# Chunked linear attention block followed by a tile-routed feed-forward layer

A Trainium2 kernel in raw Bass, and a series of changes to it. Each change is traced through the code, then its result is given.

The kernel walks eight steps of 512 tokens (two sequences, four groups each): a layer norm, transposes, a Gelu hidden product, the q, k and v products, and causal attention in 128-token chunks with a running state in `s_ps`. TensorE works in PSUM banks such as `ring[0]` to `ring[2]`, `sc_ps` and `w_ps`. To keep precision, ScalarE rounds operands to float32r, VectorE computes the remainder, and `mm3` sums three products of the two parts. The attention output is normalised and added to `xres`, most rows go to `sorted_rows` in DRAM grouped by tile, and they are read back as slots and pairs for the tile feed-forward products. Each engine runs its own instruction stream, and named counting semaphores such as `fill`, `xnT_lo`, `xb_hi` and `o_cen` order the streams.

## The inputs

The reference program's inputs, by name, type and shape:

~~~text
L0_attn_x: float32 [2, 2048, 256]
L0_attn_W1q: float32 [256, 256]
L0_attn_b1q: float32 [256]
L0_attn_W2q: float32 [256, 256]
L0_attn_b2q: float32 [256]
L0_attn_W1k: float32 [256, 256]
L0_attn_b1k: float32 [256]
L0_attn_W2k: float32 [256, 256]
L0_attn_b2k: float32 [256]
L0_attn_W1v: float32 [256, 256]
L0_attn_b1v: float32 [256]
L0_attn_W2v: float32 [256, 256]
L0_attn_b2v: float32 [256]
L0_attn_ln_w: float32 [256]
L0_attn_ln_b: float32 [256]
L0_ffn_tile_sigs: float32 [8, 32]
L0_ffn_W: float32 [8, 256, 256]
L0_ffn_b: float32 [8, 256]
~~~

## The kernel

This version passes the check below. Parts that the changes do not touch are left out, as marked.

~~~python
from contextlib import ExitStack
import concourse.bass as bass
from concourse import mybir
F32 = mybir.dt.float32
F32R = mybir.dt.float32r
I32 = mybir.dt.int32
ALU = mybir.AluOpType
ACT = mybir.ActivationFunctionType
AX_X = mybir.AxisListType.X
P = 128
NB = 2
T = 2048
C = 256
KC = C // P
GT = 512
CH = GT // P
PER = T // GT
STEPS = NB * PER
LAST = STEPS - 1
NT = 8
DP = 32
EPS = 1e-5
INV_SCALE = float((C * 512) ** -0.5)
NJ = T // P
SHIFT, RSTD, PLACE = C, C + 1, C + 2
ROW = C + 16
DENSE = 2
SLOTS = NB * NJ - DENSE + NT - 1
FIRST = (STEPS - 2) * CH - NT + 1
EARLY = (STEPS - 1) * CH - NT + 1
AMID, INNER, MIDDLE, LATER = 1, 5, 8, 10
CLASSES = PER
NOWHERE = 2 * NB * T
FILLS = 14
WARM = (16, 2, 4)
SPLIT = ((0, 0), (0, 1), (1, 0))
Q, K, V = range(3)
SPLITS = PER * CH - 1
XR = 3
SIGNED, MATCHED, SLOTTED, ROUTED = 3, 9, 34, 41
NEAREST = float(3 << 22)
BELOW = 255 / 512
PARTS = 6
def mk_seq_kernel(nc, x, w1, w2, bias_cols, rows3, sigs2, ffn_w, ffn_b, pe, out):
    sorted_rows = nc.dram_tensor("sorted_rows", [SLOTS * P, ROW], F32, kind="Internal").ap()
# ... lines 46 to 48 left out
    with ExitStack() as ctx:
        def sb(name, shape, dt=F32):
            return ctx.enter_context(nc.sbuf_tensor(name, shape, dt))
        def ps(name):
            return ctx.enter_context(nc.psum_tensor(name, [P, 512], F32))
        def sem(name):
            return ctx.enter_context(nc.semaphore(name))
# ... lines 56 to 70 left out
        xt = [reads.enter_context(nc.sbuf_tensor(f"xt{i}", [P, CH, C], F32)) for i in range(2)]
        reads.close()
        XB = 4
# ... lines 74 to 132 left out
        aggr_first = sem("aggr_first")
        var_first = sem("var_first")
        rstd_first = sem("rstd_first")
        xn_half = sem("xn_half")
        var1 = sem("var1")
        rstd1 = sem("rstd1")
        shift1 = sem("shift1")
        xn_done = sem("xn_done")
        res_done = sem("res_done")
        fill = sem("fill")
        xnT_hi = sem("xnT_hi")
        xnT_lo = sem("xnT_lo")
        gelu = sem("gelu")
        h_hi = sem("h_hi")
        h_lo_dve = sem("h_lo_dve")
        q_hi = sem("q_hi")
        q_lo = sem("q_lo")
        eye_set = sem("eye_set")
        k_hi = sem("k_hi")
        k_lo = sem("k_lo")
        v_sum = sem("v_sum")
        v_hi = sem("v_hi")
        v_lo = sem("v_lo")
        ktok_hi = sem("ktok_hi")
        ktok_lo = sem("ktok_lo")
# ... lines 158 to 234 left out
        hT = attention.enter_context(nc.sbuf_tensor("hT", [P, 6, 2, GT], F32R))
        peT = hT[0:2 * DP, 4:6].rearrange("p m a n -> p (m a n)")
        attention.close()
        H_ROWS = 6 * GT // ROW
        T_ROWS = 12 * GT // ROW
        ALL_ROWS = H_ROWS + T_ROWS
        REUSED = SLOTS - ALL_ROWS
        in_hT = sb("slot_rows", [P, T_ROWS, ROW])
        def row_buf(n):
            i = n % ALL_ROWS
            if i < H_ROWS:
                return in_h32[:, i * ROW:i * ROW + ROW]
            return in_hT[:, i - H_ROWS]
        LOADS = 8
        PAIRS = (SLOTS - AMID) // 2
        assert AMID + 2 * PAIRS == SLOTS
        def place(m):
            return m if m < LATER else LATER if m == PAIRS else m + 1
        def pair_t(p):
            if p < MIDDLE:
                return sc_ps if p < INNER else ring[1]
            return [ring[0], sc_ps, ring[1]][(p - MIDDLE) % 3]
        def pair_y(m):
            return w_ps if m < MIDDLE else [ring[2], w_ps, s_ps][(m - MIDDLE) % 3]
# ... lines 259 to 263 left out
                return xb_all[:, at:at + 2].rearrange("p r a n -> p (r a n)")[:, a * GT:a * GT + GT]
            if m % XB < 2:
                return xnT[:, m % XB].rearrange("p k n -> p (k n)")[:, a * GT:a * GT + GT]
            return xb_all[:, m % XB * 2 - 4:m % XB * 2 - 2].rearrange("p r a n -> p (r a n)")[:, a * GT:a * GT + GT]
        def pair_rows(m):
            i = (AMID + 2 * m) % ALL_ROWS
            if i + 2 <= H_ROWS:
                return in_h32[:, i * ROW:i * ROW + 2 * ROW].rearrange("p (b d) -> p b d", b=2)
            if i >= H_ROWS and i + 2 <= ALL_ROWS:
                return in_hT[:, i - H_ROWS:i - H_ROWS + 2, :]
            return None
        kept = [sc_ps, w_ps, ring[2], sc_ps]
        def q_chunk(k, c):
            return [q_eye[:, k, c, 0, :], q_low[:, k, c, :]]
        def q_from(k, j):
            return [q_eye[:, k, j:CH, 0, :], q_low[:, k, j:CH, :]]
        off_at = [0, 3 * P, 5 * P]
        sc_off = ktok[:, :, :, :].rearrange("p a c d -> p a (c d)")
        sc_bank = [sc_ps[:, 0:4 * P], ring[2][:, 0:3 * P], ring[0][:, 0:2 * P], ring[0][:, 2 * P:3 * P]]
        last_o = [o_ps[0], o_ps[1], s_ps, o_ps[0]]
        def dense_rows(e):
            return xres[LAST % XR][:, CH - DENSE + e, :]
        rconst = sem("rconst")
        tiles_in = sem("tiles_in")
        rv = sem("rv")
# ... lines 289 to 308 left out
        def alone(eng, gate):
            eng.sem_inc(gate, 1)
        def cols(c):
            return slice(c * P, (c + 1) * P)
        def splits_before(s, c):
            return SPLITS * (s // PER) + CH * (s % PER) + c
        def has_state(s, c):
            return s % PER > 0 or c > 0
        def tiles_turned(s):
            return min(s, 3) + max(0, min(s - 3, 1)) * 2 + max(0, s - 4)
        def state_kept(s, c):
            return s != LAST and (s % PER < PER - 1 or c < CH - 1)
        def sent_before(s):
            return [16 * (CH * len(range(i, s, XR)) - (DENSE if s > LAST and i == LAST % XR else 0))
                    for i in range(XR)]
        @block.sync
        def _(sp):
            def load_x(s):
                sp.dma_start(xt[s % 2][:, :, :], x_gbp[s // PER, s % PER]).then_inc(x_in[s % 2], 16)
            ffn_v = ffn_w.rearrange("t (k p) d -> p t k d", p=P)
            def load_tile(t):
                if t < 2:
                    sp.wait_ge(w_lo, 5)
                else:
                    sp.wait_ge(wf_t, t - 1)
                sp.dma_start(tile_stage[t % 2], ffn_v[:, t]).then_inc(tile_in[t % 2], 16)
# ... lines 335 to 358 left out
            def load_slot(n):
                if n >= LOADS:
                    sp.wait_ge(slot_in[n % LOADS], 16 * (n // LOADS))
                sp.dma_start(row_buf(n), slot_rows[n]).then_inc(slot_in[n % LOADS], 16)
            def rows_there(s):
                for i in range(XR):
                    sp.wait_ge(row_out[i], sent_before(s)[i])
# ... lines 366 to 369 left out
            rows_there(LAST - 1)
            sp.wait_ge(fill, FILLS * LAST + 10)
            for n in range(H_ROWS, SLOTS):
                if n == FIRST:
                    sp.wait_ge(fill, FILLS * LAST + 14)
                    rows_there(LAST)
                if n == EARLY:
# ... lines 377 to 388 left out
        def _(te):
            def mm3(o, lhs, rhs, start=True, stop=True, check=False):
                n = len(lhs)
                for k in range(n):
                    for i, (a, c) in enumerate(SPLIT):
                        last = te.matmul(o, lhs[k][a], rhs[k][c], start=start and k == 0 and i == 0,
                                         stop=stop and k == n - 1 and i == 2, skip_group_check=check)
                return last
            def wpair(m, k, n0, n1):
                return [w_sp[:, m, a, k, n0:n1] for a in range(2)]
            def kept_busy(n):
                for i in range(n):
                    te.matmul(ring[2][:, :], warm_r[:, 0:P], warm_r[:, :], start=True, stop=True)
            def first_transposes():
                te.wait_ge(xn_half, 1)
                for k in range(KC):
                    for c in range(2):
                        te.transpose(ring[k][:, cols(c)], xn[:, c, cols(k)], ident[:, :])
                kept_busy(WARM[1])
                te.wait_ge(xn_done, 1)
                for k in range(KC):
                    for c in range(2, CH):
                        last = te.transpose(ring[k][:, cols(c)], xn[:, c, cols(k)], ident[:, :])
                    last.then_inc(fill, 1)
            def front_transposes(s):
                te.wait_ge(xn_done, s + 1)
                te.wait_ge(v_sum, 2 * s)
                for k in range(KC):
                    for c in range(CH):
                        last = te.transpose(ring[k][:, cols(c)], xn[:, c, cols(k)], ident[:, :])
                    last.then_inc(fill, 1)
            tiles = []
            def tile_number():
                n = len(tiles)
                if n < SLOTS:
                    if n == 0:
                        te.wait_ge(tiles_in, 16)
                    tiles.append(te.value_load(tile_i[0:1, n:n + 1], min_val=0, max_val=(NT - 1) * C))
            def bank_free(s, m):
                te.wait_ge(h_lo_dve, PARTS * s + m + 1)
            def front_h(s, ms, first):
                for m in ms:
                    if 4 <= s < 8:
                        tile_number()
                        tile_number()
                    if m >= 3:
                        bank_free(s, m - 3)
                    elif m == 0 and s:
                        te.wait_ge(sc_mask, CH * s - 1)
                    if first and m == 0:
                        te.wait_ge(w1q_lo, 1)
                    elif first and m % 2 == 0:
                        te.wait_ge(w_lo, m // 2)
                    for k in range(KC):
                        if m == 0:
                            te.wait_ge(xnT_lo, 2 * s + 1 + k)
                        last = mm3(ring[(2 + m) % 3][:, :], [wpair(m // 2, k, m % 2 * P, m % 2 * P + P)],
                                   [[xnT[:, a, k, :] for a in range(2)]], start=k == 0, stop=k == KC - 1)
                    last.then_inc(fill, 1)
            def rests_made(s, which):
                te.wait_ge(h_lo_dve, PARTS * s + 2 * which + 2)
            def front_qk(s, which, first):
                rests_made(s, which)
                if first:
                    te.wait_ge(w_lo, 3 + which)
                for j in (2 * which, 2 * which + 1):
                    if j < 3:
                        bank_free(s, 3 + j)
                    else:
                        te.wait_ge(q_lo, 2 * s + 1)
                    mm3(ring[(8 + j) % 3][:, :], [wpair(3 + which, k, j % 2 * P, j % 2 * P + P) for k in range(KC)],
                        [[hT[:, 2 * which + k, a, :] for a in range(2)] for k in range(KC)]).then_inc(fill, 1)
            def front_v(s, first):
                rests_made(s, 2)
                if first:
                    te.wait_ge(w_lo, 5)
                for j in range(2):
# ... lines 466 to 469 left out
                    for c in (2 * j, 2 * j + 1):
                        last = mm3(ring[j][:, c % 2 * C:c % 2 * C + C],
                                   [[hT[:, 4 + k, a, cols(c)] for a in range(2)] for k in range(KC)],
                                   [wpair(5, k, 0, C) for k in range(KC)])
                    last.then_inc(fill, 1)
            def front_scores(s):
                te.wait_ge(q_lo, 2 * s + 2)
# ... lines 477 to 494 left out
            def back_chunk(s, c):
                back_state(s, c)
                back_scores(s, c)
# ... lines 498 to 518 left out
            def back_scores(s, c):
                if c == 0:
                    te.wait_ge(sc_lo, s + 1)
                mm3(o_ps[c % 2][:, 0:C], [[scT[:, a, cols(c)] for a in range(2)]],
                    [[vtok[:, a, c, :] for a in range(2)]], start=not has_state(s, c)).then_inc(o_ready, 1)
# ... lines 524 to 532 left out
            def route_scores():
                te.wait_ge(rv, SIGNED)
                te.wait_ge(table_in, 16)
                for j in range(NJ):
                    last = te.matmul(sc_ps[:, j * NT:j * NT + NT], peT[:, cols(j)], sgn_r[:, :],
                                     start=True, stop=True)
                last.then_inc(rp, 1)
            def route_counts():
                te.wait_ge(rv, MATCHED)
                te.wait_ge(rconst, 5)
                oh = onehot[:, :, :].rearrange("p t j -> p (t j)")
                te.matmul(sc_ps[:, 128:256], lower[:, :], oh, start=True, stop=True)
                te.matmul(sc_ps[:, 256:384], ones[:, :], oh, start=True, stop=True).then_inc(rp, 1)
            te.wait_ge(warm_set, 1)
            kept_busy(WARM[0])
            te.wait_ge(consts, 2)
            first_transposes()
            kept_busy(WARM[2])
            front_h(0, range(4), True)
            route_scores()
            front_h(0, (4, 5), True)
            front_qk(0, 0, True)
            front_qk(0, 1, True)
            route_counts()
            front_v(0, True)
            te.wait_ge(rv, MATCHED + 1)
            front_scores(0)
            def dense_products(e, g):
                i = NT // 2 * e + g
                if i == 0:
                    te.wait_ge(xb_lo, AMID + LATER + 1)
                if i < 2:
                    te.wait_ge(o_cen, CH * STEPS)
                else:
                    te.wait_ge(dense_done, 2 * (i - 1))
# ... lines 568 to 570 left out
            def last_scores(j):
                if j == 1:
                    te.wait_ge(q_lo, 2 * STEPS)
                    te.wait_ge(k_lo, 2 * STEPS)
                    te.wait_ge(sc_lo, LAST)
                elif j == 0:
                    te.wait_ge(xb_lo, AMID + INNER)
                elif j == 2:
                    te.wait_ge(v_sum, 2 * STEPS - 1)
                last = mm3(sc_bank[j].rearrange("p (c n) -> p c n", n=P),
                           [[kT[:, a, k, cols(j)] for a in range(2)] for k in range(KC)],
# ... lines 582 to 594 left out
            def last_out(c):
                if c == 0:
                    te.wait_ge(v_lo, 2 * STEPS)
                    te.wait_ge(off_lo, 3)
                    te.wait_ge(sc_lo, STEPS)
                pairs = []
                for j in range(c):
# ... lines 602 to 606 left out
            def slot_transposes(n):
                te.wait_ge(xnb_done, n + 1)
                te.wait_ge(ones_set, 1)
                te.wait_ge(sc_lo, LAST)
                for k in range(KC):
                    last = te.transpose(sc_ps[:, cols(k)], xn[:, n % CH, cols(k)], ident[:, :])
                last.then_inc(xb_t, 1)
            def slot_products(n):
                te.wait_ge(xb_lo, n + 1)
                te.wait_ge(wf_lo, NT)
                mm3(w_ps[:, 0:C], [[xb_all[:, n % XB, a, cols(k)] for a in range(2)] for k in range(KC)],
                    [[wf[:, a, k, bass.ds(tiles[n], C)] for a in range(2)] for k in range(KC)]).then_inc(y_ps, 1)
# ... lines 619 to 749 left out
            for g in range(1, NT // 2):
                dense_products(1, g)
        @block.scalar
        def _(act):
            act.dma_start(sig_in[:, :], sigs2).then_inc(sigs_in, 16)
            act.dma_start(b_cols[:, :, :].rearrange("p a k -> p (a k)"), bias_cols).then_inc(cols_in, 16)
            act.wait_ge(consts, 3)
            nc.scalar.activation(warm[:, :], half[:, 0:1], ACT.Gelu)
            def xnT_rounded(s):
                for k in range(KC):
                    act.wait_ge(fill, FILLS * s + 1 + k)
                    nc.scalar.copy(xnT[:, 0, k, :], ring[k][:, :]).then_inc(xnT_hi, 1)
            def hidden(s, m):
                act.wait_ge(fill, FILLS * s + 3 + m)
                full = ring[(2 + m) % 3][:, :]
                nc.scalar.activation(full, ring[(2 + m) % 3][:, :], ACT.Gelu,
                                     bias=b1c[:, m // 2, m % 2:m % 2 + 1]).then_inc(gelu, 1)
                act.wait_ge(gelu, 6 * s + m + 1)
                nc.scalar.copy(hT[:, m, 0, :], full).then_inc(h_hi, 1)
            def q_rounded(s, j):
                if j == 0:
                    act.wait_ge(o_ready, CH * s)
                act.wait_ge(fill, FILLS * s + 9 + j)
                nc.scalar.activation(q_eye[:, j, :, 0, :], ring[(8 + j) % 3][:, :].rearrange("p (c n) -> p c n", c=CH),
                                     ACT.Identity,
                                     bias=b2c[:, Q, j:j + 1]).then_inc(q_hi, 1)
            def k_rounded(s, j):
                act.wait_ge(fill, FILLS * s + 11 + j)
                nc.scalar.activation(kT[:, 0, j, :], ring[(10 + j) % 3][:, :], ACT.Identity,
                                     bias=b2c[:, K, j:j + 1]).then_inc(k_hi, 1)
            def v_rounded(s, j):
                act.wait_ge(v_sum, 2 * s + 1 + j)
                nc.scalar.copy(vtok[:, 0, 2 * j:2 * j + 2, :], v32[:, 2 * j:2 * j + 2, :]).then_inc(v_hi, 1)
            def scores_rounded(s):
                if s < LAST:
                    act.wait_ge(sc_mask, CH * s + CH)
                else:
                    act.wait_ge(diagonal, CH - 1)
                nc.scalar.copy(scT[:, 0, :], sc32[:, :]).then_inc(sc_hi, 1)
            def ktok_rounded(s, c):
                act.wait_ge(scores, CH * s + c + 1)
                nc.scalar.copy(ktok[:, 0, c, :], kept[c][:, P:P + C]).then_inc(ktok_hi, 1)
            def state_rounded(s, c):
                if state_kept(s, c):
                    act.wait_ge(s_ready, splits_before(s, c) + 1)
                    nc.scalar.copy(state[:, 0, :], s_ps[:, :]).then_inc(s_hi, 1)
            def out_squared(s, c):
                i = CH * s + c
                act.wait_ge(o_cen, i + 1)
                if s:
                    act.wait_ge(o_sq, i + 1 - CH)
                    act.wait_ge(var2, s)
                nc.scalar.activation(o_junk[:, c, :], o_ps[c % 2][:, 0:C], ACT.Square, accum_out=sq2[:, c:c + 1]
                                     ).then_inc(o_sq, 1)
            def lead_norm(s, cs):
                if cs[0] == 0:
                    act.wait_ge(shift1, s)
                    act.wait_ge(fill, FILLS * (s - 1) + 2)
                for c in cs:
                    last = nc.scalar.activation(xn[:, c, :], xt[s % 2][:, c, :], ACT.Identity, bias=sh1[:, c:c + 1],
                                                scale=rs1[:, c:c + 1])
                if cs[-1] == CH - 1:
                    last.then_inc(xn_done, 1)
            def tile_rounded(t):
                act.wait_ge(wf_t, t + 1)
                nc.scalar.copy(wf[:, 0, :, t * C:t * C + C], w_ps[:, :].rearrange("p (k n) -> p k n", k=KC)
                               ).then_inc(wf_hi, 1)
            act.wait_ge(w_in[0], 16)
            nc.scalar.copy(w_sp[:, 0, 0, :, :], w_stage[:, 0, :, :]).then_inc(w1q_hi, 1)
            xnT_rounded(0)
            act.wait_ge(cols_in, 16)
            for m in range(6):
                if m == 4:
                    act.wait_ge(rp, 1)
                hidden(0, m)
            act.wait_ge(blank_set, 2)
            act.dma_start(sorted_rows.rearrange("(n p) d -> p n d", p=P),
                          blank[:, :].unsqueeze(1).broadcast_to([P, SLOTS, ROW])).then_inc(blank_in, 16)
            q_rounded(0, 0)
            lead_norm(1, (0,))
            q_rounded(0, 1)
            lead_norm(1, (1,))
# ... lines 832 to 840 left out
            def row_norm(n, at):
                if n < SLOTS:
                    act.wait_ge(slot_in[n % LOADS], 16 * (n // LOADS) + 16)
                else:
                    act.wait_ge(shift3, STEPS + 1)
                r = row_buf(n) if n < SLOTS else dense_rows(n - SLOTS)
                nc.scalar.activation(xn[:, at % CH, 0:C - 1], r[:, 0:C - 1], ACT.Identity, bias=r[:, SHIFT:SHIFT + 1],
                                     scale=r[:, RSTD:RSTD + 1]).then_inc(xnb_done, 1)
            def slot_norm(n):
                act.wait_ge(fill, FILLS * LAST + 2)
                row_norm(n, n)
            def pair_norm(m):
                p = place(m)
                if p >= 2:
                    act.wait_ge(xb_t, AMID + p - 1)
                elif p == 1:
                    act.wait_ge(xb_t, AMID)
                for h in range(2):
                    row_norm(AMID + 2 * m + h, AMID + 2 * p + h)
            def pair_rounded(m):
                p = place(m)
                act.wait_ge(xb_t, AMID + p + 1)
                if 0 < m < MIDDLE:
                    act.wait_ge(y_ps, m)
                elif MIDDLE <= m < MIDDLE + 2:
                    act.wait_ge(fill, FILLS * LAST + 8)
                elif MIDDLE <= m < MIDDLE + XB:
                    act.wait_ge(y_ps, AMID + MIDDLE)
                elif 0 < m < PAIRS:
                    act.wait_ge(y_ps, AMID + m - XB + 1)
                nc.scalar.copy(pair_xb(m, 0), pair_t(p)[:, :]).then_inc(xb_hi, 1)
            def slot_rounded(n):
                act.wait_ge(xb_t, n + 1)
                act.wait_ge(res_done, STEPS)
                nc.scalar.copy(xb_all[:, n % XB, 0, :], sc_ps[:, 0:C]).then_inc(xb_hi, 1)
            def last_rounded(j):
                act.wait_ge(diagonal, (2, 1, 3)[j])
                w = (CH - 1 - j) * P
                nc.scalar.copy(sc_off[:, 0, off_at[j]:off_at[j] + w], sc_bank[j][:, P:P + w]).then_inc(off_hi, 1)
            for s in range(LAST - 1):
                xnT_rounded(s + 1)
                scores_rounded(s)
                state_rounded(s, 0)
                hidden(s + 1, 0)
                hidden(s + 1, 1)
                out_squared(s, 0)
                state_rounded(s, 1)
                hidden(s + 1, 2)
                hidden(s + 1, 3)
                out_squared(s, 1)
                state_rounded(s, 2)
                if s == 3:
# ... lines 893 to 938 left out
            pair_norm(2)
            out_squared(s, 2)
            out_squared(s, 3)
            pair_rounded(2)
            q_rounded(LAST, 0)
            state_rounded(s, 3)
            q_rounded(LAST, 1)
            pair_norm(3)
            pair_rounded(3)
            k_rounded(LAST, 0)
            k_rounded(LAST, 1)
            pair_norm(4)
            pair_rounded(4)
            v_rounded(LAST, 0)
            v_rounded(LAST, 1)
            last_rounded(1)
            last_rounded(0)
            pair_norm(5)
            last_rounded(2)
            scores_rounded(LAST)
            pair_rounded(5)
            pair_norm(6)
            pair_rounded(6)
            pair_norm(7)
            pair_rounded(7)
# ... lines 964 to 976 left out
        def _(dve):
            def first_half(h):
                dve.wait_ge(x_in[0] if h else x_half, 16)
                for c in (2 * h, 2 * h + 1):
                    nc.vector.bn_stats(st1[:, c, :], xt[0][:, c, :]).then_inc(stat1, 1)
# ... lines 982 to 987 left out
                these = slice(2 * h, 2 * h + 2)
                nc.vector.tensor_scalar(ve1[:, these], mv1[:, these, 1], EPS, None, ALU.add).then_inc(var_first, 1)
            def first_norm(h):
                dve.wait_ge(rstd_first, h + 1)
                for c in (2 * h, 2 * h + 1):
                    last = nc.vector.tensor_scalar(xn[:, c, :], xt[0][:, c, :], mv1[:, c, 0:1], rs1[:, c:c + 1],
                                                   ALU.subtract, ALU.mult)
                last.then_inc(xn_done if h else xn_half, 1)
            def lead_stat(s):
                dve.wait_ge(x_in[s % 2], 16 * (s // 2 + 1))
                for c in range(CH):
                    nc.vector.bn_stats(st1[:, c, :], xt[s % 2][:, c, :]).then_inc(stat1, 1)
            def lead_var(s):
                dve.wait_ge(stat1, CH * s + CH)
                alone(dve, gate_dve)
                if s > 1:
                    dve.wait_ge(shift1, s - 1)
                for c in range(CH):
                    last = nc.vector.bn_aggr(mv1[:, c, :], st1[:, c, :])
                last.then_inc(aggr1, 1)
            def xnT_rest(s):
                for k in range(KC):
                    dve.wait_ge(xnT_hi, 2 * s + 1 + k)
                    nc.vector.tensor_tensor(xnT[:, 1, k, :], ring[k][:, :], xnT[:, 0, k, :].bitcast(F32),
                                            ALU.subtract).then_inc(xnT_lo, 1)
            def h_rest(s, m):
                dve.wait_ge(h_hi, 6 * s + m + 1)
                nc.vector.tensor_tensor(hT[:, m, 1, :], ring[(2 + m) % 3][:, :], hT[:, m, 0, :].bitcast(F32),
                                        ALU.subtract).then_inc(h_lo_dve, 1)
            def q_rest(s, js=(0, 1)):
                for j in js:
                    dve.wait_ge(q_hi, 2 * s + 1 + j)
                    nc.vector.scalar_tensor_tensor(out=q_low[:, j], in0=ring[(8 + j) % 3][:, :].rearrange("p (c n) -> p c n", c=CH),
                                                   scalar=b2c[:, Q, j:j + 1], in1=q_eye[:, j, :, 0, :].bitcast(F32),
                                                   op0=ALU.add, op1=ALU.subtract).then_inc(q_lo, 1)
            def k_rest(s, j):
                dve.wait_ge(k_hi, 2 * s + 1 + j)
                nc.vector.scalar_tensor_tensor(out=kT[:, 1, j, :], in0=ring[(10 + j) % 3][:, :],
                                               scalar=b2c[:, K, j:j + 1], in1=kT[:, 0, j, :].bitcast(F32),
                                               op0=ALU.add, op1=ALU.subtract).then_inc(k_lo, 1)
            def chunk_rest(s, c):
                dve.wait_ge(ktok_hi, CH * s + c + 1)
                nc.vector.tensor_tensor(ktok[:, 1, c, :], kept[c][:, P:P + C], ktok[:, 0, c, :].bitcast(F32),
                                        ALU.subtract).then_inc(ktok_lo, 1)
                nc.vector.tensor_tensor(sc32[:, cols(c)], kept[c][:, 0:P], tril[:, :], ALU.mult).then_inc(sc_mask, 1)
            def v_biased(s, j):
                dve.wait_ge(fill, FILLS * s + 13 + j)
                nc.vector.tensor_tensor(v32[:, 2 * j:2 * j + 2, :], ring[j][:, :].rearrange("p (c d) -> p c d", c=2),
                                        b2v_row[:, :].unsqueeze(1).broadcast_to([P, 2, C]),
                                        ALU.add).then_inc(v_sum, 1)
            def scores_rest(s):
                dve.wait_ge(sc_hi, s + 1)
                nc.vector.tensor_tensor(scT[:, 1, :], sc32[:, :], scT[:, 0, :].bitcast(F32),
                                        ALU.subtract).then_inc(sc_lo, 1)
            def state_cleared():
                nc.vector.memset(s_ps[:, :], 0.0).then_inc(zeroed, 1)
            def state_rest(s, c):
                if state_kept(s, c):
                    dve.wait_ge(s_hi, splits_before(s, c) + 1)
                    nc.vector.tensor_tensor(state[:, 1, :], s_ps[:, :], state[:, 0, :].bitcast(F32),
                                            ALU.subtract).then_inc(s_lo, 1)
                    if s == PER - 1 and c == CH - 2:
                        dve.wait_ge(s_lo, SPLITS)
                        state_cleared()
            def out_centred(s, c):
                i = CH * s + c
                o = (last_o[c] if s == LAST else o_ps[c % 2])[:, 0:C]
                dve.wait_ge(o_ready, i + 1)
                if s < LAST:
                    nc.vector.tensor_tensor(cen[:, c, :], o, lnw_row[:, :], ALU.mult).then_inc(o_cen, 1)
                    return
                nc.vector.bn_stats(st2[:, c, :], o).then_inc(o_stat, 1)
            def last_aggregates(cs):
                dve.wait_ge(o_stat, cs[-1] + 1)
                alone(dve, gate_dve)
                for c in cs:
                    last = nc.vector.bn_aggr(mv2[:, c, :], st2[:, c, :])
                last.then_inc(o_aggr, 1)
            def last_centred(cs):
                dve.wait_ge(o_aggr, cs[0] // 2 + 1)
                for c in cs:
                    nc.vector.scalar_tensor_tensor(out=cen[:, c, :], in0=last_o[c][:, 0:C], scalar=mv2[:, c, 0:1],
                                                   in1=lnw_row[:, :], op0=ALU.subtract, op1=ALU.mult).then_inc(o_cen, 1)
            def x1_final(s, cs):
                if cs[0] == 0 or s == LAST:
                    dve.wait_ge(o_cen, CH * s + (CH if s < LAST else cs[-1] + 1))
                    dve.wait_ge(rstd2, s + 1 + (s == LAST) * (cs[0] // 2))
                    dve.wait_ge(res_done, s + 1)
                for c in cs:
                    nc.vector.scalar_tensor_tensor(out=xres[s % XR][:, c, 0:C], in0=cen[:, c, :],
                                                   scalar=rs2[:, c:c + 1], in1=xres[s % XR][:, c, 0:C],
                                                   op0=ALU.mult, op1=ALU.add).then_inc(x1_made, 1)
            def x1_stats(s, cs):
                dve.wait_ge(x1_made, CH * s + cs[-1] + 1)
                for c in cs:
                    last = nc.vector.bn_stats(st3[:, c, :], xres[s % XR][:, c, 0:C])
                last.then_inc(stat3, 1)
            def x1_var(s, cs):
                part = s + 1 + (s == LAST) * (cs[0] // 2)
                these = slice(cs[0], cs[-1] + 1)
                dve.wait_ge(stat3, part)
                alone(dve, gate_dve)
                if s:
                    dve.wait_ge(shift3, s)
                for c in cs:
                    last = nc.vector.bn_aggr(mv3[:, c, :], st3[:, c, :])
                last.then_inc(aggr3, 1)
                if s == LAST:
                    dve.wait_ge(aggr3, part)
                    nc.vector.tensor_scalar(nm3[:, these], mv3[:, these, 0], -1.0, None, ALU.mult)
                    nc.vector.tensor_scalar(ve3[:, these], mv3[:, these, 1], EPS, None, ALU.add).then_inc(var3, 1)
            def tile_rest(t):
                dve.wait_ge(wf_hi, t + 1)
                nc.vector.tensor_tensor(wf[:, 1, :, t * C:t * C + C], w_ps[:, :].rearrange("p (k n) -> p k n", k=KC),
                                        wf[:, 0, :, t * C:t * C + C].bitcast(F32), ALU.subtract).then_inc(wf_lo, 1)
            done = [0]
            def link(ins):
                done[0] += 1
                ins.then_inc(rv, 1)
                dve.wait_ge(rv, done[0])
            def over_t(a):
                return a.unsqueeze(1).broadcast_to([P, NT, NJ])
            def over_j(a):
                return a.unsqueeze(2).broadcast_to([P, NT, NJ])
            def by_j(a):
                return a.rearrange("p t j -> p j t")
            def route_signs():
                dve.wait_ge(sigs_in, 16)
                link(nc.vector.tensor_scalar(sgn[:, 0, :], sig_in[:, :], 0.0, None, ALU.is_gt))
                link(nc.vector.tensor_scalar(sgn[:, 1, :], sig_in[:, :], 0.0, None, ALU.is_lt))
                link(nc.vector.tensor_tensor(sgn_r[:, :], sgn[:, 0, :], sgn[:, 1, :], ALU.subtract))
# ... lines 1119 to 1127 left out
            def route_ranks():
                dve.wait_ge(rp, 2)
                link(nc.vector.tensor_copy(ranks[:, :, :, :].rearrange("p a t j -> p (a t j)"), sc_ps[:, 128:384]))
# ... lines 1131 to 1157 left out
            def route_chosen():
                link(nc.vector.tensor_tensor(
                    chosen[:, :, :, :],
                    sizes[:, 1:1 + 2 * CLASSES, :].unsqueeze(2).broadcast_to([P, 2 * CLASSES, NJ, NT]),
                    by_j(onehot[:, :, :]).unsqueeze(1).broadcast_to([P, 2 * CLASSES, NJ, NT]), ALU.mult))
                link(nc.vector.tensor_reduce(mine[:, 0:2 * CLASSES, :], chosen[:, :, :, :], AX_X, ALU.add))
            def route_slots():
                over_shape = [P, CLASSES - 1, NB, NJ]
                def per_class(i):
                    return mine[:, i:i + CLASSES - 1, :].unsqueeze(2).broadcast_to(over_shape)
# ... lines 1168 to 1188 left out
                                                    in1=classes[:, :], op0=ALU.mult, op1=ALU.add))
                link(nc.vector.tensor_copy(column[:, :], passed[:, :]))
                assert done[0] == ROUTED, done
            nc.vector.memset(warm_r[:, :].bitcast(F32), 1.0).then_inc(warm_set, 1)
            state_cleared()
            first_half(0)
            first_half(1)
            first_norm(0)
            first_norm(1)
            dve.wait_ge(w1q_hi, 1)
            nc.vector.tensor_tensor(w_sp[:, 0, 1, :, :], w_stage[:, 0, :, :], w_sp[:, 0, 0, :, :].bitcast(F32),
                                    ALU.subtract).then_inc(w1q_lo, 1)
            xnT_rest(0)
            route_signs()
            dve.wait_ge(w_in[3], 16)
            nc.vector.tensor_scalar(w_stage[:, 3, :, :], w_stage[:, 3, :, :], INV_SCALE, None,
                                    ALU.mult).then_inc(w_scaled, 1)
            h_rest(0, 0)
            dve.wait_ge(w_in[5], 16)
            nc.vector.tensor_reduce(w_mean[:, :], w_stage[:, 5, :, :], AX_X, ALU.add).then_inc(w_even, 1)
            h_rest(0, 1)
            dve.wait_ge(w_even, 1)
            nc.vector.tensor_scalar(w_mean[:, :], w_mean[:, :], -1.0 / C, None, ALU.mult).then_inc(w_even, 1)
            h_rest(0, 2)
            dve.wait_ge(w_even, 2)
# ... lines 1214 to 1246 left out
            def slot_rest(n):
                dve.wait_ge(xb_hi, n + 1)
                nc.vector.tensor_tensor(xb_all[:, n % XB, 1, :], sc_ps[:, 0:C],
                                        xb_all[:, n % XB, 0, :].bitcast(F32), ALU.subtract).then_inc(xb_lo, 1)
            def slot_out(n):
                dve.wait_ge(y_ps, n + 1)
                r = row_buf(n)[:, 0:C]
                nc.vector.tensor_tensor(r, w_ps[:, 0:C], r, ALU.add).then_inc(y_done, 1)
            def pair_rest(m):
                p = place(m)
                dve.wait_ge(xb_hi, AMID + p + 1)
                nc.vector.tensor_tensor(pair_xb(m, 1), pair_t(p)[:, :], pair_xb(m, 0).bitcast(F32),
                                        ALU.subtract).then_inc(xb_lo, 1)
            def pair_out(m):
                dve.wait_ge(y_ps, AMID + m + 1)
                y = pair_y(m)[:, :].rearrange("p (b c) -> p b c", b=2)
                r = pair_rows(m)
                if r is not None:
                    last = nc.vector.tensor_tensor(r[:, :, 0:C], y, r[:, :, 0:C], ALU.add)
                else:
                    for h in range(2):
                        r = row_buf(AMID + 2 * m + h)[:, 0:C]
                        last = nc.vector.tensor_tensor(r, y[:, h, :], r, ALU.add)
                last.then_inc(y_done, 1)
# ... lines 1271 to 1279 left out
            def dense_pair(e, g):
                dense_out(e, 2 * g)
                dense_out(e, 2 * g + 1)
            def last_masked(j):
                dve.wait_ge(scores, CH * LAST + (2, 1, 3, 3)[j])
                made = nc.vector.tensor_tensor(sc32[:, cols(j)], sc_bank[j][:, 0:P], tril[:, :], ALU.mult)
                if j != 2:
                    made.then_inc(diagonal, 1)
            def last_v_rest(j):
                dve.wait_ge(v_hi, 2 * LAST + 1 + j)
                nc.vector.tensor_tensor(vtok[:, 1, 2 * j:2 * j + 2, :], v32[:, 2 * j:2 * j + 2, :],
                                        vtok[:, 0, 2 * j:2 * j + 2, :].bitcast(F32), ALU.subtract).then_inc(v_lo, 1)
            def last_rest(j):
                dve.wait_ge(off_hi, (2, 1, 3)[j])
                at, w = off_at[j], (CH - 1 - j) * P
                nc.vector.tensor_tensor(sc_off[:, 1, at:at + w], sc_bank[j][:, P:P + w],
                                        sc_off[:, 0, at:at + w].bitcast(F32), ALU.subtract).then_inc(off_lo, 1)
# ... lines 1297 to 1349 left out
            s = LAST - 1
            dve.wait_ge(fill, FILLS * LAST + 2)
            nc.vector.memset(xn[:, :, C - 1:C], 1.0).then_inc(ones_set, 1)
            h_rest(LAST, 0)
            x1_stats(s - 1, range(CH))
# ... lines 1355 to 1379 left out
            pair_rest(3)
            x1_var(s, range(CH))
            k_rest(LAST, 0)
            k_rest(LAST, 1)
            state_rest(s, 3)
            pair_out(3)
            pair_rest(4)
            v_biased(LAST, 0)
            v_biased(LAST, 1)
            last_masked(1)
            last_v_rest(0)
            last_rest(1)
            last_masked(0)
            last_v_rest(1)
            last_rest(0)
            last_masked(2)
            last_masked(3)
            last_rest(2)
            scores_rest(LAST)
            pair_out(4)
            pair_rest(5)
            out_centred(LAST, 0)
            out_centred(LAST, 1)
            last_aggregates((0, 1))
            last_centred((0, 1))
            pair_out(5)
            pair_rest(6)
            x1_final(LAST, (0, 1))
            x1_stats(LAST, (0, 1))
            x1_var(LAST, (0, 1))
            out_centred(LAST, 2)
            out_centred(LAST, 3)
            last_aggregates((2, 3))
            last_centred((2, 3))
            pair_out(6)
            pair_rest(7)
            x1_final(LAST, (2, 3))
            pair_rest(8)
            x1_stats(LAST, (2, 3))
# ... lines 1419 to 1448 left out
        def _(pool):
            nc.gpsimd.memset(ident[:, :], 0.0).then_inc(consts, 1)
            pool.wait_ge(consts, 1)
            nc.gpsimd.affine_select(out=ident[:, :], in_=ident[:, :], compare_op=ALU.not_equal, fill=1.0, base=0,
                                    pattern=[[-1, P]], channel_multiplier=1).then_inc(consts, 1)
            nc.gpsimd.memset(half[:, :], -0.5).then_inc(consts, 1)
            nc.gpsimd.memset(eps[:, :], EPS)
            for i in range(XR):
# ... lines 1457 to 1460 left out
            def rstd_lead(s):
                pool.wait_ge(aggr1, s)
                nc.gpsimd.tensor_scalar(nm1[:, :], mv1[:, :, 0], -1.0, None, ALU.mult)
                nc.gpsimd.tensor_tensor(ve1[:, :], mv1[:, :, 1], eps[:, :], ALU.add).then_inc(var1, 1)
                pool.wait_ge(var1, s)
                nc.gpsimd.tensor_tensor(rs1[:, :], ve1[:, :], half[:, :], ALU.pow).then_inc(rstd1, 1)
                pool.wait_ge(rstd1, s)
                nc.gpsimd.tensor_tensor(sh1[:, :], nm1[:, :], rs1[:, :], ALU.mult).then_inc(shift1, 1)
# ... lines 1469 to 1621 left out
_INS = ['L0_attn_x', 'L0_attn_W1q', 'L0_attn_b1q', 'L0_attn_W2q', 'L0_attn_b2q', 'L0_attn_W1k', 'L0_attn_b1k',
        'L0_attn_W2k', 'L0_attn_b2k', 'L0_attn_W1v', 'L0_attn_b1v', 'L0_attn_W2v', 'L0_attn_b2v', 'L0_attn_ln_w',
        'L0_attn_ln_b', 'L0_ffn_tile_sigs', 'L0_ffn_W', 'L0_ffn_b']
def kernel(**inputs):
# ... lines 1626 to 1643 left out
    ap = {name: nc.dram_tensor(name, a.shape, _mybir.dt.from_np(a.dtype), kind="ExternalInput").ap()
          for name, a in arrays.items()}
    out = nc.dram_tensor("out_0_dram", (NB, T, C), F32, kind="ExternalOutput").ap()
# ... lines 1647 to 1651 left out
~~~

## The check

Each version is built for the chip and then run in the instruction-level simulator with its race detector on. The run must end, and the outputs must be finite and agree with the reference within bounds. A version can fail by a data race (a PSUM bank conflict among them), a semaphore race, a deadlock, NaN or inf, wrong values, a read of memory that it has not written, or a refusal by the build. The simulator fills memory that was never written with NaN and refuses most reads of bytes that still belong to an earlier tile.

## Change 1, to the kernel above

~~~diff
--- before.py
+++ after.py
@@ -142,6 +142,9 @@
         fill = sem("fill")
         xnT_hi = sem("xnT_hi")
         xnT_lo = sem("xnT_lo")
+        half_fill = sem("half_fill")
+        half_hi = sem("half_hi")
+        half_lo = sem("half_lo")
         gelu = sem("gelu")
         h_hi = sem("h_hi")
         h_lo_dve = sem("h_lo_dve")
@@ -403,7 +406,8 @@
                 te.wait_ge(xn_half, 1)
                 for k in range(KC):
                     for c in range(2):
-                        te.transpose(ring[k][:, cols(c)], xn[:, c, cols(k)], ident[:, :])
+                        last = te.transpose(ring[k][:, cols(c)], xn[:, c, cols(k)], ident[:, :])
+                    last.then_inc(half_fill, 1)
                 kept_busy(WARM[1])
                 te.wait_ge(xn_done, 1)
                 for k in range(KC):
@@ -435,9 +439,7 @@
                         bank_free(s, m - 3)
                     elif m == 0 and s:
                         te.wait_ge(sc_mask, CH * s - 1)
-                    if first and m == 0:
-                        te.wait_ge(w1q_lo, 1)
-                    elif first and m % 2 == 0:
+                    if first and m % 2 == 0:
                         te.wait_ge(w_lo, m // 2)
                     for k in range(KC):
                         if m == 0:
@@ -445,6 +447,18 @@
                         last = mm3(ring[(2 + m) % 3][:, :], [wpair(m // 2, k, m % 2 * P, m % 2 * P + P)],
                                    [[xnT[:, a, k, :] for a in range(2)]], start=k == 0, stop=k == KC - 1)
                     last.then_inc(fill, 1)
+            def first_hidden():
+                te.wait_ge(w1q_lo, 1)
+                for h in range(2):
+                    these = slice(h * GT // 2, (h + 1) * GT // 2)
+                    for k in range(KC):
+                        if h == 0:
+                            te.wait_ge(half_lo, k + 1)
+                        else:
+                            te.wait_ge(xnT_lo, k + 1)
+                        last = mm3(ring[2][:, these], [wpair(0, k, 0, P)], [[xnT[:, a, k, these] for a in range(2)]],
+                                   start=k == 0, stop=k == KC - 1)
+                last.then_inc(fill, 1)
             def rests_made(s, which):
                 te.wait_ge(h_lo_dve, PARTS * s + 2 * which + 2)
             def front_qk(s, which, first):
@@ -548,7 +562,8 @@
             te.wait_ge(consts, 2)
             first_transposes()
             kept_busy(WARM[2])
-            front_h(0, range(4), True)
+            first_hidden()
+            front_h(0, (1, 2, 3), True)
             route_scores()
             front_h(0, (4, 5), True)
             front_qk(0, 0, True)
@@ -759,6 +774,15 @@
                 for k in range(KC):
                     act.wait_ge(fill, FILLS * s + 1 + k)
                     nc.scalar.copy(xnT[:, 0, k, :], ring[k][:, :]).then_inc(xnT_hi, 1)
+            def first_rounded():
+                for h in range(2):
+                    these = slice(h * GT // 2, (h + 1) * GT // 2)
+                    for k in range(KC):
+                        if h == 0:
+                            act.wait_ge(half_fill, k + 1)
+                        else:
+                            act.wait_ge(fill, k + 1)
+                        nc.scalar.copy(xnT[:, 0, k, these], ring[k][:, these]).then_inc(xnT_hi if h else half_hi, 1)
             def hidden(s, m):
                 act.wait_ge(fill, FILLS * s + 3 + m)
                 full = ring[(2 + m) % 3][:, :]
@@ -816,7 +840,7 @@
                                ).then_inc(wf_hi, 1)
             act.wait_ge(w_in[0], 16)
             nc.scalar.copy(w_sp[:, 0, 0, :, :], w_stage[:, 0, :, :]).then_inc(w1q_hi, 1)
-            xnT_rounded(0)
+            first_rounded()
             act.wait_ge(cols_in, 16)
             for m in range(6):
                 if m == 4:
@@ -1010,6 +1034,14 @@
                     dve.wait_ge(xnT_hi, 2 * s + 1 + k)
                     nc.vector.tensor_tensor(xnT[:, 1, k, :], ring[k][:, :], xnT[:, 0, k, :].bitcast(F32),
                                             ALU.subtract).then_inc(xnT_lo, 1)
+            def first_rest():
+                for h in range(2):
+                    these = slice(h * GT // 2, (h + 1) * GT // 2)
+                    for k in range(KC):
+                        dve.wait_ge(xnT_hi if h else half_hi, k + 1)
+                        nc.vector.tensor_tensor(xnT[:, 1, k, these], ring[k][:, these],
+                                                xnT[:, 0, k, these].bitcast(F32), ALU.subtract
+                                                ).then_inc(xnT_lo if h else half_lo, 1)
             def h_rest(s, m):
                 dve.wait_ge(h_hi, 6 * s + m + 1)
                 nc.vector.tensor_tensor(hT[:, m, 1, :], ring[(2 + m) % 3][:, :], hT[:, m, 0, :].bitcast(F32),
@@ -1198,7 +1230,7 @@
             dve.wait_ge(w1q_hi, 1)
             nc.vector.tensor_tensor(w_sp[:, 0, 1, :, :], w_stage[:, 0, :, :], w_sp[:, 0, 0, :, :].bitcast(F32),
                                     ALU.subtract).then_inc(w1q_lo, 1)
-            xnT_rest(0)
+            first_rest()
             route_signs()
             dve.wait_ge(w_in[3], 16)
             nc.vector.tensor_scalar(w_stage[:, 3, :, :], w_stage[:, 3, :, :], INV_SCALE, None,
~~~

The first step's transposes, rounding, remainders and first hidden product are split into two column halves, with `half_fill`, `half_hi` and `half_lo` ordering the first half. Two things are to be checked: whether the reads of `ring[k]`'s first half never overlap another engine's access to that bank, and whether the second half's `start` in `ring[2]` leaves the first half's finished sums intact.

`ring[k]` is one bank of 512 fp32 columns. TensorE raises `half_fill` after chunks 0 and 1, runs `kept_busy(WARM[1])` on `ring[2]`, passes `te.wait_ge(xn_done, 1)` and transposes chunks 2 and 3 into columns 256 to 511 of the same `ring[0]`. The first copy of `first_rounded()` on ScalarE, behind `act.wait_ge(half_fill, k + 1)`, reads columns 0 to 255. Its end is signalled by `half_hi`, whose one waiter is `first_rest()`; on VectorE that stands behind `first_norm(1)`, which raises `xn_done`. So nothing holds the second transposes until the copy has read.

The Trainium skill's page "PSUM — Partial Sum Buffer" says that two engines on one bank and quadrant collide even at disjoint columns, and that a start clears a bank's status bits but not its data. In `ring[2]`, the six matmuls of the first half end before the second half's start, and later ones write columns 256 to 511, so those sums survive.

The unordered pair is ScalarE's read of `ring[0]` against TensorE's write. `first_rest()` reads the bank with the same exposure, but only after `half_hi`, so the copy meets it first.

Verdict: it fails with a data race.

Result: the version failed with a data race.

~~~text
PsumBankConflict: PSUM bank conflict (core 0): Activation READ(ring0) and the earlier PE WRITE(ring0) both use PSUM bank 0, partitions 0-31, and nothing orders them: the earlier instruction is PE instruction #24 and engine Activation is only synchronized with PE instructions through #18. Two engines may not access one 2048-byte PSUM bank within the same 32-partition quadrant at the same time, reads included and whether or not their bytes overlap (here partitions 0-127 on PE and 0-127 on Activation): the bank is one single-ported RAM per partition and the hardware does not arbitrate. On trn2 the NEFF runs to completion and NRT reports TRAINIUM_NC_ERROR_TYPE_PSUM_COLLISION (NRT_EXEC_COMPLETED_WITH_ERR, code 1004), a colliding read can return corrupted data and a colliding Activation or DVE write is mostly dropped; measured for every pairing of a PE write, an Activation read or write and a DVE read or write in one block, clean across quadrants and across banks. Order the two with a semaphore wait, or put them on different banks. (neuron-cc's scheduler fences such pairs, in a pass concourse does not run; Tile serializes the accesses to each PSUM bank.)
[cut]
~~~

## Change 2, to the kernel above

~~~diff
--- before.py
+++ after.py
@@ -435,9 +435,7 @@
                         bank_free(s, m - 3)
                     elif m == 0 and s:
                         te.wait_ge(sc_mask, CH * s - 1)
-                    if first and m == 0:
-                        te.wait_ge(w1q_lo, 1)
-                    elif first and m % 2 == 0:
+                    if first and m % 2 == 0:
                         te.wait_ge(w_lo, m // 2)
                     for k in range(KC):
                         if m == 0:
~~~

The TensorE wait on `w1q_lo` before the first hidden product is removed, and that product now waits on `w_lo` at 0 and on `xnT_lo`. Two things are to be checked: whether `xnT_lo` reaching 1 implies that VectorE's write of `w_sp[:, 0, 1]` has landed, and whether ScalarE's write of `w_sp[:, 0, 0]` is ordered before the product through `w1q_hi`.

On VectorE the subtraction that writes `w_sp[:, 0, 1, :, :]` is issued just before `xnT_rest(0)`, whose first subtraction raises `xnT_lo` to 1 when it ends. TensorE's `m == 0` product passes `te.wait_ge(w_lo, m // 2)` at 0 and then stops at `te.wait_ge(xnT_lo, 2 * s + 1 + k)`, which is 1 for `k` = 0. The Trainium skill's page "VectorE: DVE Perf Modes" states that the drain after an op is no data-visibility fence. Here the subtraction whose end raises `xnT_lo` comes after the weight write in VectorE's strict FIFO queue, and TensorE waits for that increment before its read, so the write has landed.

ScalarE's copy into `w_sp[:, 0, 0, :, :]` raises `w1q_hi` on completion, and `dve.wait_ge(w1q_hi, 1)` stands before VectorE's weight subtraction. The chain `w1q_hi`, VectorE, `xnT_lo` therefore orders that copy before the product too.

The `m == 1` product reads the same weights later on TensorE. Products 2 and 4 keep their waits for `w_lo` at 1 and 2, so each weight read remains ordered.

Verdict: it passes the check.

Result: the version passed the check.

## Change 3, on top of change 2

~~~diff
--- before.py
+++ after.py
@@ -142,6 +142,9 @@
         fill = sem("fill")
         xnT_hi = sem("xnT_hi")
         xnT_lo = sem("xnT_lo")
+        half_fill = sem("half_fill")
+        half_hi = sem("half_hi")
+        half_lo = sem("half_lo")
         gelu = sem("gelu")
         h_hi = sem("h_hi")
         h_lo_dve = sem("h_lo_dve")
@@ -273,6 +276,7 @@
                 return in_hT[:, i - H_ROWS:i - H_ROWS + 2, :]
             return None
         kept = [sc_ps, w_ps, ring[2], sc_ps]
+        first_bank = [[sc_ps, w_ps], ring[0:2]]
         def q_chunk(k, c):
             return [q_eye[:, k, c, 0, :], q_low[:, k, c, :]]
         def q_from(k, j):
@@ -403,7 +407,8 @@
                 te.wait_ge(xn_half, 1)
                 for k in range(KC):
                     for c in range(2):
-                        te.transpose(ring[k][:, cols(c)], xn[:, c, cols(k)], ident[:, :])
+                        last = te.transpose(first_bank[0][k][:, cols(c)], xn[:, c, cols(k)], ident[:, :])
+                    last.then_inc(half_fill, 1)
                 kept_busy(WARM[1])
                 te.wait_ge(xn_done, 1)
                 for k in range(KC):
@@ -443,6 +448,18 @@
                         last = mm3(ring[(2 + m) % 3][:, :], [wpair(m // 2, k, m % 2 * P, m % 2 * P + P)],
                                    [[xnT[:, a, k, :] for a in range(2)]], start=k == 0, stop=k == KC - 1)
                     last.then_inc(fill, 1)
+            def first_hidden():
+                te.wait_ge(w1q_lo, 1)
+                for h in range(2):
+                    these = slice(h * GT // 2, (h + 1) * GT // 2)
+                    for k in range(KC):
+                        if h == 0:
+                            te.wait_ge(half_lo, k + 1)
+                        else:
+                            te.wait_ge(xnT_lo, k + 1)
+                        last = mm3(ring[2][:, these], [wpair(0, k, 0, P)], [[xnT[:, a, k, these] for a in range(2)]],
+                                   start=k == 0, stop=k == KC - 1)
+                last.then_inc(fill, 1)
             def rests_made(s, which):
                 te.wait_ge(h_lo_dve, PARTS * s + 2 * which + 2)
             def front_qk(s, which, first):
@@ -546,7 +563,8 @@
             te.wait_ge(consts, 2)
             first_transposes()
             kept_busy(WARM[2])
-            front_h(0, range(4), True)
+            first_hidden()
+            front_h(0, (1, 2, 3), True)
             route_scores()
             front_h(0, (4, 5), True)
             front_qk(0, 0, True)
@@ -757,6 +775,15 @@
                 for k in range(KC):
                     act.wait_ge(fill, FILLS * s + 1 + k)
                     nc.scalar.copy(xnT[:, 0, k, :], ring[k][:, :]).then_inc(xnT_hi, 1)
+            def first_rounded():
+                for h in range(2):
+                    these = slice(h * GT // 2, (h + 1) * GT // 2)
+                    for k in range(KC):
+                        if h == 0:
+                            act.wait_ge(half_fill, k + 1)
+                        else:
+                            act.wait_ge(fill, k + 1)
+                        nc.scalar.copy(xnT[:, 0, k, these], ring[k][:, these]).then_inc(xnT_hi if h else half_hi, 1)
             def hidden(s, m):
                 act.wait_ge(fill, FILLS * s + 3 + m)
                 full = ring[(2 + m) % 3][:, :]
@@ -814,7 +841,7 @@
                                ).then_inc(wf_hi, 1)
             act.wait_ge(w_in[0], 16)
             nc.scalar.copy(w_sp[:, 0, 0, :, :], w_stage[:, 0, :, :]).then_inc(w1q_hi, 1)
-            xnT_rounded(0)
+            first_rounded()
             act.wait_ge(cols_in, 16)
             for m in range(6):
                 if m == 4:
@@ -1008,6 +1035,14 @@
                     dve.wait_ge(xnT_hi, 2 * s + 1 + k)
                     nc.vector.tensor_tensor(xnT[:, 1, k, :], ring[k][:, :], xnT[:, 0, k, :].bitcast(F32),
                                             ALU.subtract).then_inc(xnT_lo, 1)
+            def first_rest():
+                for h in range(2):
+                    these = slice(h * GT // 2, (h + 1) * GT // 2)
+                    for k in range(KC):
+                        dve.wait_ge(xnT_hi if h else half_hi, k + 1)
+                        nc.vector.tensor_tensor(xnT[:, 1, k, these], first_bank[h][k][:, these],
+                                                xnT[:, 0, k, these].bitcast(F32), ALU.subtract
+                                                ).then_inc(xnT_lo if h else half_lo, 1)
             def h_rest(s, m):
                 dve.wait_ge(h_hi, 6 * s + m + 1)
                 nc.vector.tensor_tensor(hT[:, m, 1, :], ring[(2 + m) % 3][:, :], hT[:, m, 0, :].bitcast(F32),
@@ -1196,7 +1231,7 @@
             dve.wait_ge(w1q_hi, 1)
             nc.vector.tensor_tensor(w_sp[:, 0, 1, :, :], w_stage[:, 0, :, :], w_sp[:, 0, 0, :, :].bitcast(F32),
                                     ALU.subtract).then_inc(w1q_lo, 1)
-            xnT_rest(0)
+            first_rest()
             route_signs()
             dve.wait_ge(w_in[3], 16)
             nc.vector.tensor_scalar(w_stage[:, 3, :, :], w_stage[:, 3, :, :], INV_SCALE, None,
~~~

The first step's work up to its first hidden product is split into column halves, and the first half's transposes go to `sc_ps` and `w_ps` through `first_bank`. Two things are to be checked: whether `sc_ps` and `w_ps` have no other user until `first_rest` is done, and whether `first_rounded` and `first_rest` read each half from the bank its transposes wrote.

After the diff TensorE transposes chunks 0 and 1 into `sc_ps` and `w_ps`, then runs `first_hidden()`, which waits for `half_lo` at 1 and 2 before its first-half products. `first_rest` raises those counts as its reads of the two banks end. `route_scores()`, the next call in that stream to write `sc_ps`, comes after `first_hidden()`, so the banks are held long enough.

`first_rest` reads `first_bank[h][k]`, the bank that was written. `first_rounded` instead copies `ring[k][:, these]` for both halves. For `h` = 0 and `k` = 0 it waits for `half_fill` at 1 and reads columns 0 to 255 of `ring[0]`. TensorE has by then written `ring[2]` in `kept_busy` and columns 0 to 255 of `sc_ps`, but nothing in those columns of `ring[0]`. Its later transposes put chunks 2 and 3 in columns 256 to 511 of `ring[0]`, and `front_h` with `m` = 1, which fills all of `ring[0]`, is behind `half_lo`, hence behind this copy.

ScalarE reads columns that hold nothing written. The copy also shares `ring[0]`'s bank with unordered transposes, but its operand is unwritten in either order of the two, so the read itself is refused.

Verdict: it reads memory that it has not written, or goes out of bounds.

Result: the version read memory that it had not written, or went out of bounds.

~~~text
RuntimeError: Attempt to read data for psum tensor ring0 (id: 1) accessed memory that's uninitialized
~~~
